# A change to a kernel

A Trainium2 kernel in raw Bass. Each change is traced through the code before it is run; then its result is given, and at the end why.

## The inputs

From the reference program:

~~~python
kernel_name = 'mk_metaformer_d2_conv_nchw256_r4_7bec02'
~~~

The reference program's inputs, by name, type and shape:

~~~text
x: float32 [16, 64, 16, 16]
L0_conv_w_qkv: float32 [768, 64]
L0_conv_w_out: float32 [64, 256]
L0_conv_b_out: float32 [64]
L0_ffn_W_gat: float32 [64, 16]
L0_ffn_att_src: float32 [4, 4]
L0_ffn_att_dst: float32 [4, 4]
L0_ffn_b_gat: float32 [16]
L0_ffn_ln_gamma: float32 [16]
L0_ffn_ln_beta: float32 [16]
L0_ffn_W1: float32 [4, 64, 128]
L0_ffn_b1: float32 [4, 128]
L0_ffn_W2: float32 [4, 128, 64]
L0_ffn_b2: float32 [4, 64]
L0_ffn_edge_index: int32 [2, 262144]
L1_conv_W_qkv: float32 [384, 64]
L1_conv_W_out: float32 [64, 128]
L1_conv_b_out: float32 [64]
L1_conv_g_norm: float32 [64]
L1_conv_g_out: float32 [64]
L1_ffn_Wg: float32 [64, 8]
L1_ffn_bg: float32 [8]
L1_ffn_W1: float32 [8, 64, 256]
L1_ffn_b1: float32 [8, 256]
L1_ffn_W2: float32 [8, 256, 64]
L1_ffn_b2: float32 [8, 64]
~~~

## The kernel

This version passes the check below. Parts that the changes do not touch are left out, as marked.

~~~python
from contextlib import ExitStack
import concourse.bass as bass
from concourse import mybir
F32 = mybir.dt.float32
BF16 = mybir.dt.bfloat16
I32 = mybir.dt.int32
ALU = mybir.AluOpType
ACT = mybir.ActivationFunctionType
X = mybir.AxisListType.X
RMAX = bass.bass_isa.ReduceOp.max
P = 128
B, C, HW = 16, 64, 256
NODES = B * HW
NT = NODES // P
QT = 8
NQ = NT // QT
QB = 4
HEADS, NE0 = 4, 4
F0 = HEADS * NE0
HID0 = 128
NE1, HID1 = 8, 256
NH1 = HID1 // P
RING = 8
# ... lines 24 to 32 left out
ITERS = GC // ITC
# ... lines 34 to 39 left out
G0 = NODES // XT0 // ITERS
OT = XT0 // P
LO = NODES // P
FV = F0 + HEADS
FS = HEADS + F0
FD = 2 * HEADS
FH = FV // 2
HEAD_DIM = 32
LN_C_EPS, LN_T_EPS, LN_EPS, RMS_EPS = 1e-6, 1e-5, 1e-5, 1e-12
SLOPE = 0.2
def metaformer(nc, ins, table_s, table_d, out):
    (x, w_qkv0, w_out0, b_out0, W_gat, att_src, att_dst, b_gat, ln_gamma, ln_beta, W1_0, b1_0, W2_0, b2_0,
     edges, w_qkv1, w_out1, b_out1, g_norm, g_out, Wg, bg, W1_1, b1_1, W2_1, b2_1) = ins
    with ExitStack() as ctx:
        def sb(name, shape, dt=F32):
            return ctx.enter_context(nc.sbuf_tensor(name, shape, dt))
        sems = {}
        def sem(name):
            if name not in sems:
                sems[name] = ctx.enter_context(nc.semaphore(name))
            return sems[name]
        PS = ctx.enter_context(nc.psum_tensor("PS", [P, 8, 512], F32))
        ident = sb("ident", [P, P])
        ident_b = sb("ident_b", [P, P], BF16)
        zeros = sb("zeros", [P, FH * LO])
        ones = sb("ones", [3, P], BF16)
        b2row = sb("b2row", [3, NE0 * C])
        b2bias = sb("b2bias", [3, NE0 * C], BF16)
        iota_i = sb("iota_i", [P, P], I32)
# ... lines 69 to 75 stand in the diff
        wqkv1 = sb("wqkv1", [P, 3, C])
        wo0 = sb("wo0", [C, 256])
        wo1 = sb("wo1", [C, P])
        b1r0 = sb("b1r0", [NE0, P])
        b1r1 = sb("b1r1", [NE1 * NH1, P])
        wkvT0 = sb("wkvT0", [C, 512])
        wqkvT1 = sb("wqkvT1", [C, 384])
        cols = sb("cols", [P, 3 * C + NE0 + NE1 * NH1])
        woT0 = cols[:, 0:2 * C].rearrange("p (g c) -> p g c", g=2)
        woT1 = cols[:, 2 * C:3 * C].rearrange("p (g c) -> p g c", g=1)
        b1c0 = cols[:, 3 * C:3 * C + NE0]
        b1c1 = cols[:, 3 * C + NE0:]
# ... lines 88 to 91 left out
        w2_0 = sb("w2_0", [HID0, NE0, C])
        b2x3 = sb("b2x3", [3 * NE1, C])
        b2s = sb("b2s", [3 * NE1, 3, C], BF16)
        pick = sb("pick", [3 * NE1, NE1, P], BF16)
# ... lines 96 to 99 left out
        gparts = sb("gparts", [P, NT, 3, NE1], BF16)
# ... lines 101 to 103 left out
        bo1 = sb("bo1", [P, C])
# ... lines 105 to 107 left out
        xt = sb("xt", [P, NT, C])
        xn = sb("xn", [P, NT, C])
        sq = sb("sq", [P, NT, C])
        num = sb("num", [P, 2, NT, FV])
        red = sb("red", [P, 8, NT])
# ... lines 113 to 118 left out
        big = sb("big", [P, 12800])
# ... lines 120 to 139 left out
        gT = wide[0:3 * NE1, 6144:8192].bitcast(BF16)
# ... lines 141 to 163 left out
        last = sb("last", [P, FS])
# ... lines 165 to 170 left out
        nod = sb("nod", [P, 6, NT, HEADS])
        cnt = sb("cnt", [P, NT])
        sc = sb("sc", [P, 4, NT, NE1])
        hid0 = xn[:, 0:XT0 * NE0 // C, :].rearrange("p t c -> p (t c)").rearrange("p (e n) -> p e n", e=NE0)
        block = ctx.enter_context(nc.Block())
# ... lines 176 to 182 stand in the diff
            a = ap.unsqueeze(axis)
            shape = list(a.shape)
            shape[axis] = n
            return a.broadcast_to(shape)
        def nth(it, a):
            return it * NB + (a + 1)
        def row(v, n=P):
            return v.unsqueeze(0).broadcast_to([n, v.shape[0]])
        @block.sync
        def _(sp):
# ... lines 193 to 204 left out
            ):
                sp.dma_start(dst, src).then_inc(sem("conv_weights_in"), 16)
# ... lines 207 to 217 left out
            ):
                sp.dma_start(dst, src).then_inc(sem("ffn0_weights_in"), 16)
# ... lines 220 to 226 left out
            ):
                sp.dma_start(dst, src).then_inc(sem("layer1_weights_in"), 16)
# ... lines 229 to 234 left out
            sp.dma_start(last[:, :], table_s[NODES - 1:NODES, :].broadcast_to([P, FS])).then_inc(sem("last_in"), 16)
            sp.wait_ge(sem("sums_read"), 1)
            for h in range(2):
                sp.dma_start(w1_1[C * h:C * (h + 1), :].rearrange("p (e n) -> p e n", e=NE1),
# ... lines 239 to 244 left out
                             ob[0:C, 512 * q:512 * (q + 1)].rearrange("c (b n) -> c b n", b=2)).then_inc(sem("y_out"), 16)
            sp.wait_ge(sem("y_out"), 128)
# ... lines 247 to 264 stand in the diff
                                        base=-NE1 * k, pattern=[[-1, NE1], [0, P]], channel_multiplier=1)\
                    .then_inc(sem("pick_steps"), 1)
            def split_weights():
# ... lines 268 to 272 left out
                def split(src, n, parts, r0, r1):
                    split_step(nc.gpsimd.tensor_copy(parts[0], src))
                    split_step(nc.gpsimd.tensor_tensor(r0, src, parts[0], ALU.subtract))
                    split_step(nc.gpsimd.tensor_copy(parts[1], r0))
                    split_step(nc.gpsimd.tensor_tensor(r1, r0, parts[1], ALU.subtract))
                    split_step(nc.gpsimd.tensor_copy(parts[2], r1))
                pool.wait_ge(sem("layer1_weights_in"), 144)
                n3 = 3 * NE1
                split(b2x3[:, :], C, [b2s[:, k, :] for k in range(3)], rsc[0:n3, 0, 0:C], rsc[0:n3, 1, 0:C])
                split(wg[:, :], NE1, [wg_s[:, k, :] for k in range(3)], rsc[:, 0, 0:NE1], rsc[:, 1, 0:NE1])
                split_step(nc.gpsimd.tensor_copy(wg_s[C:P, 2, :], wg_s[C:P, 0, :]))
                pool.wait_ge(sem("experts1_in"), 48)
                for k in range(4):
                    cs = slice(512 * k, 512 * (k + 1))
# ... lines 287 to 303 stand in the diff
            nc.gpsimd.partition_all_reduce(gmax[:, 1, :], gmax[:, 0, :], P, RMAX).then_inc(sem("score_all"), 1)
            def gathers(it, t):
# ... lines 306 to 325 left out
            with nc.gpsimd.If(left > 0):
                with nc.gpsimd.Fori(0, REST) as g:
                    pool.wait_ge(sem("decoded"), g + 2)
                    nc.gpsimd.sem_inc(sem("staging_seen"), 1)
                    with nc.gpsimd.Fori(0, ITERS) as t:
# ... lines 331 to 349 stand in the diff
            nc.scalar.copy(cols[:, 0:3 * C], PS[:, 6, 0:3 * C]).then_inc(sem("weights_made"), 1)
            nc.scalar.copy(cols[:, 3 * C:], PS[:, 6, 3 * C:3 * C + NE0 + NE1 * NH1]).then_inc(sem("weights_made"), 1)
            def channel_major(stage, scale=None):
                for k in range(8):
                    act.wait_ge(sem(f"{stage}_turned"), k + 1)
                    src = PS[0:C, 6 + k % 2, :]
                    dst = xc[:, 512 * k:512 * (k + 1)]
                    if scale is None:
                        ins = nc.scalar.copy(dst, src)
                    else:
                        ins = nc.scalar.activation(dst, src, ACT.Copy, scale=scale)
                    ins.then_inc(sem(f"{stage}_xc"), 1)
            def pixel_softmax(L, G, yscale=1.0):
                N = NQ * G
                for u in range(N + 1):
                    if u < N:
# ... lines 366 to 369 left out
                        for b in range(QB):
                            bank = 2 * (u % 2) + b // 2
                            nc.scalar.activation(ek[:, u % 2, HW * b:HW * (b + 1)],
                                                 PS[:, bank, HW * (b % 2):HW * (b % 2 + 1)],
                                                 ACT.Exp, bias=nmx[:, u, b:b + 1],
                                                 accum_out=ksum[:, g, QB * q + b:QB * q + b + 1])\
                                .then_inc(sem(f"{L}_kexp"), 1)
                    if u >= 1:
# ... lines 378 to 382 left out
                        nc.scalar.copy(ekt[:, v % 2, 4:8, :], PS[:, 5, :].rearrange("p (t n) -> p t n", n=P))\
                            .then_inc(sem(f"{L}_ekt_a"), 1)
                        act.wait_ge(sem(f"{L}_ymade"), v + 1)
                        nc.scalar.activation(Ys[L == "c1"][:, g, QB * q:QB * (q + 1), :],
                                             PS[0:C, 6, :].rearrange("p (b n) -> p b n", n=P), ACT.Copy, scale=yscale)\
                            .then_inc(sem(f"{L}_yv"), 1)
            channel_major("ln0")
            pixel_softmax("c0", 2)
            for h in range(2):
# ... lines 392 to 404 stand in the diff
                for a in range(NB):
                    edge_exps(t, a)
# ... lines 407 to 419 stand in the diff
                with nc.scalar.Fori(0, REST) as g:
                    with nc.scalar.Fori(0, ITERS) as t:
                        for a in range(NB):
# ... lines 423 to 428 stand in the diff
                nc.scalar.activation(qe(u), qe(u), ACT.Exp).then_inc(sem("q_exp"), 1)
                act.wait_ge(sem("q_turned"), u + 1)
                nc.scalar.copy(qc[:, 512 * u:512 * (u + 1)], PS[:, 2 + u % 2, :]).then_inc(sem("qc_made"), 1)
            pixel_softmax("c1", 1, gn1[:, 0:1])
# ... lines 433 to 438 stand in the diff
                    act.wait_ge(sem("xs_turned"), 2 * k + a + 1)
                    nc.scalar.copy(xst[:, a, 512 * k:512 * (k + 1)], turned(2 * k + a)).then_inc(sem("xst_made"), 1)
            act.wait_ge(sem("gate_in1"), 1)
            nc.scalar.activation(sc[:, 2, :, :], sc[:, 1, :, :], ACT.Exp).then_inc(sem("gate_exp1"), 1)
            for k in range(4):
                act.wait_ge(sem("g_turned"), k + 1)
                nc.scalar.copy(gT[:, 1024 * k:1024 * (k + 1)], gates_turned(k)).then_inc(sem("gT_made"), 1)
            for m in range(8 * NE1 * NH1):
                act.wait_ge(sem("h1_made"), m + 1)
                if m >= RING:
                    act.wait_ge(sem("h1_used"), m - RING + 1)
                k = m % (NE1 * NH1)
                nc.scalar.activation(ring[:, m % RING, :], PS[:, m % 3, :], ACT.Gelu,
                                     bias=b1c1[:, k:k + 1]).then_inc(sem("h1_gelu"), 1)
        @block.tensor
        def _(pe):
            mm, tr = nc.tensor.matmul, nc.tensor.transpose
            pe.wait_ge(sem("ident_made"), 1)
            pe.wait_ge(sem("x_in"), 16)
            for q in range(NQ):
                if q >= 2:
                    pe.wait_ge(sem("xt_made"), q - 1)
                for i in range(QT):
                    t = QT * q + i
                    ins = tr(PS[:, q % 2, C * i:C * (i + 1)], xc[:, P * t:P * (t + 1)], ident[0:C, 0:C])
                ins.then_inc(sem("xt_turned"), 1)
            pe.wait_ge(sem("conv_weights_in"), 128)
            for g in range(4):
                ins = tr(PS[0:C, 4, P * g:P * (g + 1)], wkv0[:, g, :], ident[:, :])
# ... lines 468 to 476 left out
            tr(PS[:, 6, 3 * C + NE0:3 * C + NE0 + n1], b1r1[:, :], ident[0:n1, 0:n1]).then_inc(sem("weights_turned"), 1)
            def channel_major(stage, first):
                for k in range(8):
                    pe.wait_ge(sem(f"{stage}_xn"), k // 2 + 1)
                    if k >= 2:
                        pe.wait_ge(sem(f"{stage}_xc"), k - 1)
# ... lines 483 to 486 left out
                    ins.then_inc(sem(f"{stage}_turned"), 1)
            def keys_of(L, G, wk, stage, u):
                q, g = u // G, u % G
                pe.wait_ge(sem(f"{stage}_xc"), 2 * q + 2)
# ... lines 491 to 513 left out
            def attention(L, G, wk, wv, wo, stage):
                N = NQ * G
# ... lines 516 to 558 left out
            for t in range(NT):
                ins = mm(PS[:, t // 16, W24 * (t % 16):W24 * (t % 16 + 1)], xc[:, P * t:P * (t + 1)], wgat[:, :],
# ... lines 561 to 566 left out
            for k in range(2):
                mm(PS[:, k, 0:FH * LO], zeros[:, 0:P], zeros[:, :], start=True, stop=False)
            mm(PS[:, 2, 0:LO], zeros[:, 0:P], zeros[:, 0:LO], start=True, stop=False).then_inc(sem("sums_cleared"), 1)
            for name in ["prod_used"] * 2 + ["hist_used"] * HB:
# ... lines 571 to 577 stand in the diff
                                 start=False, stop=False, skip_group_check=True)
                ins.then_inc(sem("prod_used"), 1)
# ... lines 580 to 586 stand in the diff
                ins.then_inc(sem("hist_used"), 1)
            def hidden0(t, g, e):
                if e >= 2 or g >= 1:
                    pe.wait_ge(sem("h0_gelu"), t * (NE0 * G0) + (NE0 * g + e - 1))
                    nc.tensor.sem_inc(sem("h0_room"), 1)
                mm(PS[:, 3 + e % 2, 0:XT0], w1_0[:, e, :], xc[:, bass.ds(t * (XT0 * G0) + g * XT0, XT0)],
# ... lines 593 to 603 stand in the diff
                histogram(0, k)
# ... lines 605 to 617 stand in the diff
            with nc.tensor.If(left > 0):
                with nc.tensor.Fori(0, REST) as g:
# ... lines 620 to 622 left out
            for k in range(2):
                mm(PS[:, k, 0:FH * LO], zeros[:, 0:P], zeros[:, :], start=False, stop=True)
            mm(PS[:, 2, 0:LO], zeros[:, 0:P], zeros[:, 0:LO], start=False, stop=True)\
                .then_inc(sem("sums_made"), 1)
            channel_major("ln2", lambda: None)
# ... lines 628 to 655 left out
            for k in range(8):
                pe.wait_ge(sem("ln4_sum"), k // 2 + 1)
                if k >= 2:
                    pe.wait_ge(sem("x3_made"), k - 1)
# ... lines 660 to 663 left out
                for a in range(2):
# ... lines 665 to 667 left out
                    for i in range(4):
                        ins = tr(turned(j)[:, P * i:P * (i + 1)],
                                 xs[:, 4 * k + i, 2 * a:2 * a + 2, :].rearrange("p a c -> p (a c)"), ident_b[:, :])
# ... lines 671 to 674 left out
            for t in range(NT):
                for n, (a, k) in enumerate(PARTS):
# ... lines 677 to 692 stand in the diff
                    pe.wait_ge(sem("h1_gelu"), m - 2)
                for j, (a, w) in enumerate(PARTS):
# ... lines 695 to 706 stand in the diff
                    if n >= 2:
                        pe.wait_ge(sem("y_made"), n - 1)
                    for j in range(3):
                        mm(PS[0:C, 5 + n % 2, :], b2s[:, j, :], gT[:, 512 * n:512 * (n + 1)], start=(j == 0), stop=False)
                pe.wait_ge(sem("h1_gated"), m + 1)
                ins = mm(PS[0:C, 5 + n % 2, :], w2_1[:, k // NH1, k % NH1, :], ring[:, m % RING, :],
# ... lines 713 to 724 stand in the diff
            steps = [0]
            def then(ins):
                steps[0] += 1
                ins.then_inc(sem("dve_steps"), 1)
                dve.wait_ge(sem("dve_steps"), steps[0])
            for g in range(4):
                s = slice(32 * g, 32 * g + 32)
                if g == 0:
# ... lines 733 to 739 stand in the diff
            V.tensor_copy(ident_b[:, :], ident[:, :]).then_inc(sem("ident_b_made"), 1)
            for a in range(RB):
# ... lines 742 to 754 left out
            def decode(col):
# ... lines 756 to 765 left out
                yield V.tensor_scalar(dhi[:, :], k, -1.0, None, ALU.add)
                yield V.tensor_copy(dlo[:, :], lo_i)
            DECODE_STEPS = 8
            def edges_ready():
                V.tensor_reduce(flagf[:, 0:1], rows, X, ALU.max).then_inc(sem("rest_max"), 1)
# ... lines 771 to 774 left out
            def histogram_indices():
                raw = key2.bitcast(I32)
                then(V.tensor_scalar(raw, ebi[:, 1, :], P - 1, None, ALU.bitwise_and))
# ... lines 778 to 809 stand in the diff
            then(V.scalar_tensor_tensor(out=rows, in0=src_i, scalar=float(NODES), in1=dst_i, op0=ALU.mult, op1=ALU.add))
            then(V.scalar_tensor_tensor(out=key2, in0=dst_i, scalar=float(NODES) - 0.5, in1=live, op0=ALU.is_lt,
                                        op1=ALU.mult))
            then(V.scalar_tensor_tensor(out=rows, in0=rows, scalar=1.0, in1=key2, op0=ALU.add, op1=ALU.mult))
            def pixel_attention(L, G, between=lambda u: None):
                N = NQ * G
                for u in range(N + 3):
                    if u < N:
                        dve.wait_ge(sem(f"{L}_kmade"), u + 1)
                        V.tensor_reduce(nmx[:, u, :], PS[:, 2 * (u % 2):2 * (u % 2) + 2, :]
                                        .rearrange("p a (b n) -> p (a b) n", n=HW), X, ALU.max,
# ... lines 821 to 829 left out
                    if 2 <= u <= N + 1:
# ... lines 831 to 833 left out
                        V.tensor_tensor(ctxT[:, g, QB * q:QB * (q + 1), :],
                                        PS[:, 7, :].rearrange("p (b n) -> p b n", n=P), bc(blocks[:, :], 1, QB),
                                        ALU.mult).then_inc(sem(f"{L}_ctx"), 1)
                    if u >= 3:
# ... lines 838 to 845 left out
                        V.tensor_tensor(T[:, g, QB * q:QB * (q + 1), :],
                                        PS[:, 4, 0:QB * C].rearrange("p (b n) -> p b n", n=C),
                                        bc(r, 2, C), ALU.mult).then_inc(sem(f"{L}_t"), 1)
# ... lines 849 to 853 left out
            def add_attention(q):
                dve.wait_ge(sem("c0_out"), q + 1)
                T8 = slice(QT * q, QT * (q + 1))
                then(V.tensor_tensor(xt[:, T8, :], xt[:, T8, :], PS[:, q, :].rearrange("p (t c) -> p t c", c=C), ALU.add))
            dve.wait_ge(sem("ffn0_weights_in"), 144)
            then(V.tensor_tensor(attm[:, :, :], attr[:, :, :], bc(wgat[:, HEADS:FS], 1, 2), ALU.mult))
# ... lines 860 to 866 stand in the diff
            then(V.tensor_tensor(b2rest, b2row[:, :], b2parts[:, 0, :], ALU.subtract))
            then(V.tensor_copy(b2parts[:, 1, :], b2rest))
            then(V.tensor_tensor(b2parts[:, 2, :], b2rest, b2parts[:, 1, :], ALU.subtract))
            then(V.tensor_scalar(b2bias[:, :], b2parts[:, 0, :], ident[0:3, 0:1], None, ALU.mult))
            for k in range(1, 3):
                ins = V.scalar_tensor_tensor(out=b2bias[:, :], in0=b2parts[:, k, :], scalar=ident[0:3, k:k + 1],
                                             in1=b2bias[:, :], op0=ALU.mult, op1=ALU.add)
# ... lines 874 to 878 left out
            for k in range(2):
                src = PS[:, k, 0:16 * W24].rearrange("p (t f) -> p t f", f=W24)
                V.tensor_copy(tab_s[:, 16 * k:16 * (k + 1), :], src[:, :, 0:FS]).then_inc(sem("tables_read"), 1)
                V.tensor_copy(tab_d[:, 16 * k:16 * (k + 1), 0:HEADS], src[:, :, FS:W24]).then_inc(sem("tables_read"), 1)
# ... lines 883 to 887 left out
            V.scalar_tensor_tensor(out=tab_d[:, :, HEADS:FD], in0=nod[:, 4, :, :], scalar=SLOPE, in1=nod[:, 4, :, :],
                                   op0=ALU.mult, op1=ALU.max).then_inc(sem("tables_made"), 1)
            dve.wait_ge(sem("rest_all"), 1)
            V.tensor_scalar(flagi[:, :], flagf[:, 1:2], 0.5, None, ALU.is_gt).then_inc(sem("flag_made"), 1)
# ... lines 892 to 907 left out
            def one_hots(t, k):
# ... lines 909 to 911 left out
                V.tensor_tensor(hist_hi[h], bc(dhi_h[:, bass.ds(c, HC)], 1, P), iota_h[:, :, :],
                                ALU.is_equal).then_inc(sem("hist_made"), 1)
                V.tensor_tensor(hist_lo[h], bc(dlo_h[:, bass.ds(c, HC)], 1, LO), iota_h[:, 0:LO, :],
                                ALU.is_equal).then_inc(sem("hist_made"), 1)
            def edge_block(it, t, with_hist):
# ... lines 917 to 921 left out
                    dve.wait_ge(sem("dve_edge"), it * EDGE_STEPS + n[0])
# ... lines 923 to 929 stand in the diff
                    step(V.scalar_tensor_tensor(out=e2, in0=e1, scalar=SLOPE, in1=e1, op0=ALU.mult, op1=ALU.max))
# ... lines 931 to 937 left out
                    step(V.tensor_tensor(one_hi[:, b, :, :], bc(dhi[:, bass.ds(c0, EB)], 2, P), bc(iota[:, :], 1, EB),
                                         ALU.is_equal))
                    step(V.tensor_tensor(one_lo[:, b, :, :], bc(dlo[:, bass.ds(c0, EB)], 2, LO),
# ... lines 941 to 943 left out
                    V.tensor_tensor(v[:, :, 0:F0].rearrange("p j (h e) -> p j h e", e=NE0),
                                    gs[:, r, :, HEADS:FS].rearrange("p j (h e) -> p j h e", e=NE0),
                                    bc(v[:, :, F0:FV], 3, NE0), ALU.mult).then_inc(sem("rows_used"), 1)
# ... lines 947 to 989 left out
            tmp = num[:, 1, :, 0:F0]
            then(V.tensor_tensor(agg, agg, bc(gat_rows[:, 0, :], 1, NT), ALU.add))
            then(V.tensor_reduce(red[:, 0, :], agg, X, ALU.add))
            then(V.tensor_scalar(red[:, 1, :], red[:, 0, :], -1.0 / F0, None, ALU.mult))
            then(V.tensor_tensor(agg, agg, bc(red[:, 1, :], 2, F0), ALU.add))
            then(V.tensor_tensor(tmp, agg, agg, ALU.mult))
            then(V.tensor_reduce(red[:, 0, :], tmp, X, ALU.add))
            V.tensor_scalar(red[:, 2, :], red[:, 0, :], 1.0 / F0, LN_EPS, ALU.mult, ALU.add).then_inc(sem("gat_var"), 1)
            dve.wait_ge(sem("gat_rstd"), 1)
            then(V.tensor_tensor(agg, agg, bc(red[:, 3, :], 2, F0), ALU.mult))
            then(V.tensor_tensor(agg, agg, bc(gat_rows[:, 1, :], 1, NT), ALU.mult))
# ... lines 1001 to 1014 stand in the diff
                dve.wait_ge(sem(f"gate_exp{n}"), 1)
                then(V.scalar_tensor_tensor(out=sc[:, 2, :, 0:N], in0=sc[:, 3, :, 0:N], scalar=1.5,
                                            in1=sc[:, 2, :, 0:N], op0=ALU.is_lt, op1=ALU.mult))
                then(V.tensor_reduce(red[:, 5, :], sc[:, 2, :, 0:N], X, ALU.add))
                then(V.reciprocal(red[:, 6, :], red[:, 5, :]))
                g = sc[:, 3, :, 0:N]
                then(V.tensor_tensor(g, sc[:, 2, :, 0:N], bc(red[:, 6, :], 2, N), ALU.mult))
                if parts:
                    then(V.tensor_copy(gparts[:, :, 0, :], g))
                    then(V.tensor_tensor(sc[:, 1, :, :], g, gparts[:, :, 0, :], ALU.subtract))
# ... lines 1025 to 1033 stand in the diff
            def add_experts(q):
                T8 = slice(QT * q, QT * (q + 1))
                then(V.tensor_tensor(xt[:, T8, :], xt[:, T8, :], sq[:, T8, :], ALU.add))
# ... lines 1037 to 1048 stand in the diff
                    dve.wait_ge(sem("q_turned"), u - 3)
                src = PS[:, u % 2, :].rearrange("p (k d) -> p k d", d=HEAD_DIM)
                then(V.tensor_reduce(red[:, 4, 0:16], src, X, ALU.max))
                V.tensor_tensor(qe(u), src, bc(red[:, 4, 0:16], 2, HEAD_DIM), ALU.subtract).then_inc(sem("q_shifted"), 1)
                dve.wait_ge(sem("q_exp"), u + 1)
                then(V.tensor_reduce(red[:, 5, 0:16], qe(u), X, ALU.add))
                then(V.reciprocal(red[:, 6, 0:16], red[:, 5, 0:16]))
                V.tensor_tensor(qe(u), qe(u), bc(red[:, 6, 0:16], 2, HEAD_DIM), ALU.mult).then_inc(sem("q_soft"), 1)
            pixel_attention("c1", 1)
# ... lines 1058 to 1066 stand in the diff
                dve.wait_ge(sem("z_scaled"), q + 1)
# ... lines 1068 to 1074 stand in the diff
                dve.wait_ge(sem("ln4_xn"), q + 1)
                V.tensor_copy(xs[:, T8, 2, :], xn[:, T8, :])
                then(V.tensor_copy(xs[:, T8, 0, :], xn[:, T8, :]))
                then(V.tensor_tensor(sq[:, T8, :], xn[:, T8, :], xs[:, T8, 0, :], ALU.subtract))
                then(V.tensor_copy(xs[:, T8, 1, :], sq[:, T8, :]))
                V.tensor_tensor(xs[:, T8, 3, :], sq[:, T8, :], xs[:, T8, 1, :], ALU.subtract).then_inc(sem("xs_made"), 1)
# ... lines 1081 to 1087 stand in the diff
                V.tensor_tensor(y, y, PS[0:C, 5 + n % 2, :], ALU.add).then_inc(sem("y_made"), 1)
            for m in range(8 * NE1 * NH1):
                dve.wait_ge(sem("h1_gelu"), m + 1)
                dve.wait_ge(sem("g_spread"), m // NH1 + 1)
                h = ring[:, m % RING, :]
                V.tensor_tensor(h, h, PS[:, 3 + (m // NH1) % 2, :], ALU.mult).then_inc(sem("h1_gated"), 1)
                n, k = m // (NE1 * NH1), m % (NE1 * NH1)
                if n >= 1 and k == 6 or m == 8 * NE1 * NH1 - 1:
                    last_sum(n - 1 if m < 8 * NE1 * NH1 - 1 else n)
def leaky_steps(V, dst, tmp, a, b, guard):
    return (lambda: V.tensor_tensor(tmp, a, b, ALU.add),
# ... lines 1099 to 1120 left out
~~~

## The check

Each version is built for the chip and then run in the instruction-level simulator with its race detector on. The run must end, and the outputs must be finite and agree with the reference within bounds. A version can fail by a data race, a semaphore race, a deadlock, NaN or inf, wrong values, a read of memory that it has not written, or a refusal by the build. The simulator fills memory that was never written with NaN and refuses most reads of bytes that still belong to an earlier tile. The race detector takes semaphore waits and drains, with what follows from them, as order. Queue order serves between TensorE's matmuls and transposes, except in the row-tile case below; on another engine it does not order a compute instruction's write after an earlier compute instruction's read, whatever the distance. It also counts as data races, when nothing orders them, two engines on one PSUM bank and 32-partition quadrant, reads included; two matmuls from different row tiles of one tiling mode into one bank and quadrant; and two Pool instructions in which different Q7 cores both read or both write the same 16 partitions, the cores being counted from each operand's start partition. A wait on an engine's compute instruction covers its earlier compute instructions. Most reads of SBUF or PSUM bytes last written under another tensor's name are refused, padding included.

## Change 1, to the kernel above

~~~diff
--- before.py
+++ after.py
@@ -69,7 +69,6 @@
         iota = sb("iota", [P, P])
         iota_h = sb("iota_h", [P, P, HC], BF16)
         blocks = sb("blocks", [P, P])
-        before = sb("before", [P, NE1, NE1])
         mhalf = sb("mhalf", [P, NT])
         wkv0 = sb("wkv0", [P, 4, C])
         wq0 = sb("wq0", [P, 2, C])
@@ -176,7 +175,7 @@
         def turned(j):
             return PS[:, 2 + j % 4, 0:256].bitcast(BF16)
         def gates_turned(k):
-            return PS[0:3 * NE1, k % 2, :].bitcast(BF16)
+            return PS[0:3 * NE1, 5 + k % 2, :].bitcast(BF16)
         def qe(u):
             return big[:, 4096 + 512 * (u % 4):4096 + 512 * (u % 4 + 1)].rearrange("p (k d) -> p k d", d=HEAD_DIM)
         def bc(ap, axis, n):
@@ -247,18 +246,15 @@
         @block.gpsimd
         def _(pool):
             nc.gpsimd.memset(ident[:, :], 0.0).then_inc(sem("const0"), 1)
-            nc.gpsimd.memset(before[:, :, :], 1.0).then_inc(sem("const0"), 1)
             nc.gpsimd.iota(iota_i[:, :], [[1, P]], base=0, channel_multiplier=0).then_inc(sem("const0"), 1)
             nc.gpsimd.memset(zeros[:, :], 0.0).then_inc(sem("zeros_made"), 1)
             nc.gpsimd.memset(ones[:, :], 1.0).then_inc(sem("ones_made"), 1)
             nc.gpsimd.memset(pick[:, :, :], 0.0).then_inc(sem("pick_steps"), 1)
             nc.gpsimd.memset(keys[:, GC + EC:], 0.0).then_inc(sem("pad_made"), 1)
             nc.gpsimd.memset(mhalf[:, :], -0.5).then_inc(sem("zeros_made"), 1)
-            pool.wait_ge(sem("const0"), 3)
+            pool.wait_ge(sem("const0"), 2)
             nc.gpsimd.affine_select(out=ident[:, :], in_=ident[:, :], compare_op=ALU.not_equal, fill=1.0, base=0,
                                     pattern=[[-1, P]], channel_multiplier=1).then_inc(sem("ident_made"), 1)
-            nc.gpsimd.affine_select(out=before[:, :, :], in_=before[:, :, :], compare_op=ALU.is_gt, fill=0.0, base=0,
-                                    pattern=[[1, NE1], [-1, NE1]], channel_multiplier=0).then_inc(sem("before_made"), 1)
             for k in range(3):
                 pool.wait_ge(sem("pick_steps"), k + 1)
                 nc.gpsimd.affine_select(out=pick[:, :, :], in_=pick[:, :, :], compare_op=ALU.not_equal, fill=1.0,
@@ -287,17 +283,31 @@
                     split(w1_1[:, cs], 512, [w1s[:, j, cs] for j in range(3)], rsc[:, 0, :], rsc[:, 1, :])
                     split_step(nc.gpsimd.tensor_copy(w1s[C:P, 2, cs], w1s[C:P, 0, cs]))
                 nc.gpsimd.memset(rsc[:, 0, 0:1], 0.0).then_inc(sem("weights_split"), 1)
-            def inverse_roots(stage, q):
-                pool.wait_ge(sem(f"{stage}_var"), q + 1)
-                nc.gpsimd.tensor_tensor(red[:, 3, QT * q:QT * (q + 1)], red[:, 2, QT * q:QT * (q + 1)], mhalf[:, 0:QT],
-                                        ALU.pow).then_inc(sem(f"{stage}_rstd"), 1)
+            ps = [0]
+            def root_step(ins):
+                ps[0] += 1
+                ins.then_inc(sem("root_steps"), 1)
+                pool.wait_ge(sem("root_steps"), ps[0])
+            def inverse_roots(stage, scale, eps, then_rms=False):
+                tt = nc.gpsimd.tensor_tensor
+                for q in range(NQ):
+                    pool.wait_ge(sem(f"{stage}_sq"), q + 1)
+                    ss, var, r, w = (red[:, k, QT * q:QT * (q + 1)] for k in (0, 2, 3, 4))
+                    root_step(nc.gpsimd.tensor_scalar(var, ss, scale, eps, ALU.mult, ALU.add))
+                    last = tt(r, var, mhalf[:, 0:QT], ALU.pow)
+                    if then_rms:
+                        root_step(last)
+                        root_step(tt(w, r, r, ALU.mult))
+                        root_step(tt(w, w, ss, ALU.mult))
+                        root_step(nc.gpsimd.tensor_scalar(w, w, 1.0, RMS_EPS, ALU.mult, ALU.add))
+                        root_step(tt(w, w, mhalf[:, 0:QT], ALU.pow))
+                        last = tt(r, r, w, ALU.mult)
+                    last.then_inc(sem(f"{stage}_rstd"), 1)
             pool.wait_ge(sem("zeros_made"), 2)
-            for q in range(NQ):
-                inverse_roots("ln0", q)
+            inverse_roots("ln0", 1.0 / C, LN_C_EPS)
             pool.wait_ge(sem("conv_weights_in"), 128)
             nc.gpsimd.tensor_tensor(xt[:, :, :], xt[:, :, :], bc(bo0[:, :], 1, NT), ALU.add).then_inc(sem("bias_added"), 1)
-            for q in range(NQ):
-                inverse_roots("ln1", q)
+            inverse_roots("ln1", 1.0 / C, LN_T_EPS)
             pool.wait_ge(sem("rest_max"), 1)
             nc.gpsimd.partition_all_reduce(flagf[:, 1:2], flagf[:, 0:1], P, RMAX).then_inc(sem("rest_all"), 1)
             pool.wait_ge(sem("score_max"), 1)
@@ -331,19 +341,23 @@
                         gathers((g + 1) * ITERS + t, t)
             pool.wait_ge(sem("gat_var"), 1)
             nc.gpsimd.tensor_tensor(red[:, 3, :], red[:, 2, :], mhalf[:, :], ALU.pow).then_inc(sem("gat_rstd"), 1)
-            for stage in ("ln2", "ln2r"):
-                for q in range(NQ):
-                    inverse_roots(stage, q)
+            inverse_roots("ln2", 1.0 / C, LN_C_EPS, then_rms=True)
             split_weights()
-            for stage in ("ln3r", "ln4"):
-                for q in range(NQ):
-                    inverse_roots(stage, q)
+            inverse_roots("ln3r", 1.0, RMS_EPS)
+            inverse_roots("ln4", 1.0 / C, LN_T_EPS)
         @block.scalar
         def _(act):
             for q in range(NQ):
                 act.wait_ge(sem("xt_turned"), q + 1)
                 nc.scalar.copy(xt[:, QT * q:QT * (q + 1), :],
                                PS[:, q % 2, :].rearrange("p (t c) -> p t c", c=C)).then_inc(sem("xt_made"), 1)
+            def squares(stage):
+                for q in range(NQ):
+                    act.wait_ge(sem(f"{stage}_centred"), q + 1)
+                    for t in range(QT * q, QT * (q + 1)):
+                        ins = nc.scalar.activation(sq[:, t, :], xn[:, t, :], ACT.Square, accum_out=red[:, 0, t:t + 1])
+                    ins.then_inc(sem(f"{stage}_sq"), 1)
+            squares("ln0")
             act.wait_ge(sem("weights_turned"), 3)
             nc.scalar.copy(wkvT0[:, :], PS[0:C, 4, :]).then_inc(sem("weights_made"), 1)
             nc.scalar.copy(wqkvT1[:, :], PS[0:C, 5, 0:384]).then_inc(sem("weights_made"), 1)
@@ -392,13 +406,14 @@
                 act.wait_ge(sem("c0_mmade"), h + 1)
                 nc.scalar.copy(MT[:, 8 * h:8 * (h + 1), :], PS[0:C, 6 + h, :].rearrange("p (b n) -> p b n", n=C))\
                     .then_inc(sem("c0_mt"), 1)
+            squares("ln1")
             channel_major("ln1")
             for k in range(2):
                 act.wait_ge(sem("node_scores"), k + 1)
                 nc.scalar.activation(nod[:, 2 + k, :, :], nod[:, k, :, :], ACT.Exp).then_inc(sem("node_exps"), 1)
             def edge_exps(it, a):
                 act.wait_ge(sem("edge_scores"), nth(it, a))
-                act.wait_ge(sem("const0"), 3)
+                act.wait_ge(sem("const0"), 2)
                 nc.scalar.activation(val[:, a % 2, :, F0:FV], es[:, a % 2, 2, :, :], ACT.Exp)\
                     .then_inc(sem("edge_exps"), 1)
             with nc.scalar.Fori(0, ITERS) as t:
@@ -407,13 +422,13 @@
                     g, part = a * G0 // NB, a % (NB // G0)
                     for e in range(2 * part, 2 * part + 2) if part < 2 else ():
                         act.wait_ge(sem("h0_made"), t * (NE0 * G0) + (NE0 * g + e + 1))
-                        act.wait_ge(sem("const0"), 3)
+                        act.wait_ge(sem("const0"), 2)
                         nc.scalar.activation(hid0[:, e, :], PS[:, 3 + e % 2, 0:XT0], ACT.Gelu,
                                              bias=b1c0[:, e:e + 1]).then_inc(sem("h0_gelu"), 1)
                     for i in range(OT) if part == 2 else ():
                         act.wait_ge(sem("o0_made"), t * (OT * G0) + (OT * g + i + 1))
                         nc.scalar.copy(wide[:, bass.ds(t * (XT0 * 2 * G0) + (g * OT + i) * (NE0 * C), NE0 * C)],
-                                       PS[:, 5 + i % 2, 0:NE0 * C]).then_inc(sem("oute_made"), 1)
+                                       PS[:, 5 + i % 3, 0:NE0 * C]).then_inc(sem("oute_made"), 1)
             act.wait_ge(sem("flag_made"), 1)
             left = nc.scalar.value_load(flagi[0:1, 0:1], min_val=0, max_val=1)
             with nc.scalar.If(left > 0):
@@ -423,6 +438,7 @@
                             edge_exps((g + 1) * ITERS + t, a)
             act.wait_ge(sem("gate_in0"), 1)
             nc.scalar.activation(sc[:, 2, :, 0:NE0], sc[:, 1, :, 0:NE0], ACT.Exp).then_inc(sem("gate_exp0"), 1)
+            squares("ln2")
             channel_major("ln2", gn1[:, 0:1])
             for u in range(8):
                 act.wait_ge(sem("q_shifted"), u + 1)
@@ -433,6 +449,8 @@
             def copy_out(k):
                 act.wait_ge(sem("x3_turned"), k + 1)
                 nc.scalar.copy(ob[0:C, 512 * k:512 * (k + 1)], PS[0:C, k % 2, :]).then_inc(sem("x3_made"), 1)
+            squares("ln3r")
+            squares("ln4")
             for k in range(8):
                 copy_out(k)
                 for a in range(2):
@@ -571,7 +589,7 @@
                 mm(PS[:, 7, 0:P], zeros[:, 0:P], zeros[:, 0:P], start=True, stop=True).then_inc(sem(name), 1)
             def scatter(it, a):
                 pe.wait_ge(sem("prod_made"), nth(it, a))
-                pe.wait_ge(sem("const0"), 3)
+                pe.wait_ge(sem("const0"), 2)
                 for j in range(EB):
                     for k in range(2):
                         ins = mm(PS[:, k, 0:FH * LO], one_hi[:, a % 2, j, :], prod[:, a % 2, j, FH * k:FH * (k + 1), :],
@@ -580,7 +598,7 @@
             def histogram(it, k):
                 h = (k + HP) % HB
                 pe.wait_ge(sem("hist_made"), it * (2 * HI) + 2 * (k + HP + 1))
-                pe.wait_ge(sem("const0"), 3)
+                pe.wait_ge(sem("const0"), 2)
                 for c in range(HC):
                     ins = mm(PS[:, 2, 0:LO], hist_hi[h][:, :, c], hist_lo[h][:, :, c],
                              start=False, stop=False, skip_group_check=True)
@@ -593,11 +611,11 @@
                    start=True, stop=True).then_inc(sem("h0_made"), 1)
             def second0(t, g, i):
                 pe.wait_ge(sem("h0_gelu"), t * (NE0 * G0) + NE0 * (g + 1))
-                if i >= 2 or g >= 1:
-                    pe.wait_ge(sem("oute_made"), t * (OT * G0) + (OT * g + i - 1))
-                mm(PS[:, 5 + i % 2, 0:NE0 * C], ones[:, :], b2bias[:, :], start=True, stop=False, skip_group_check=True)
+                if i >= 3 or g >= 1:
+                    pe.wait_ge(sem("oute_made"), t * (OT * G0) + (OT * g + i - 2 if i >= 3 else OT * g))
+                mm(PS[:, 5 + i % 3, 0:NE0 * C], ones[:, :], b2bias[:, :], start=True, stop=False, skip_group_check=True)
                 for e in range(NE0):
-                    ins = mm(PS[:, 5 + i % 2, C * e:C * (e + 1)], hid0[:, e, P * i:P * (i + 1)], w2_0[:, e, :],
+                    ins = mm(PS[:, 5 + i % 3, C * e:C * (e + 1)], hid0[:, e, P * i:P * (i + 1)], w2_0[:, e, :],
                              start=False, stop=(e == NE0 - 1), skip_group_check=True)
                 ins.then_inc(sem("o0_made"), 1)
             for k in range(-HP, 0):
@@ -605,13 +623,13 @@
             with nc.tensor.Fori(0, ITERS) as t:
                 for a in range(NB):
                     g, part = a * G0 // NB, a % (NB // G0)
-                    for n in range(2):
-                        hidden0(t, g, 2 * part + n) if part < 2 else second0(t, g, n)
+                    for n in range(2) if part < 2 else ():
+                        hidden0(t, g, 2 * part + n)
+                    for n in range(OT) if part == 2 else ():
+                        second0(t, g, n)
                     for k in range(HB):
                         histogram(t, a * HB + k)
                     scatter(t, a)
-                    for n in range(2, OT) if part == 2 else ():
-                        second0(t, g, n)
                 pe.wait_ge(sem("oute_made"), t * (OT * G0) + OT * G0)
             pe.wait_ge(sem("flag_made"), 1)
             left = nc.tensor.value_load(flagi[0:1, 0:1], min_val=0, max_val=1)
@@ -677,16 +695,6 @@
                     ins = mm(PS[:, 7, NE1 * t:NE1 * (t + 1)], xst[:, a, P * t:P * (t + 1)], wg_s[:, k, :],
                              start=(n == 0), stop=(n == 2))
             ins.then_inc(sem("logits_made"), 1)
-            pe.wait_ge(sem("gates1"), 1)
-            pe.wait_ge(sem("x3_made"), 8)
-            for k in range(4):
-                if k >= 2:
-                    pe.wait_ge(sem("gT_made"), k - 1)
-                for i in range(8):
-                    ins = tr(gates_turned(k)[:, P * i:P * (i + 1)],
-                             gparts[:, 8 * k + i, :, :].rearrange("p a e -> p (a e)"), ident_b[:, :])
-                ins.then_inc(sem("g_turned"), 1)
-            pe.wait_ge(sem("gT_made"), 4)
             def hidden1(m):
                 n, k = m // (NE1 * NH1), m % (NE1 * NH1)
                 if m >= 3:
@@ -695,12 +703,12 @@
                     ins = mm(PS[:, m % 3, :], w1s[:, w, P * k:P * (k + 1)], xst[:, a, 512 * n:512 * (n + 1)],
                              start=(j == 0), stop=(j == 2))
                 ins.then_inc(sem("h1_made"), 1)
-                if k % NH1 == 0:
-                    g = m // NH1
-                    if g >= 2:
-                        pe.wait_ge(sem("h1_gated"), NH1 * (g - 1))
-                    mm(PS[:, 3 + g % 2, :], pick[:, k // NH1, :], gT[:, 512 * n:512 * (n + 1)],
-                       start=True, stop=True).then_inc(sem("g_spread"), 1)
+            def spread(g):
+                if g >= 2:
+                    pe.wait_ge(sem("h1_gated"), NH1 * (g - 1))
+                n = g // NE1
+                mm(PS[:, 3 + g % 2, :], pick[:, g % NE1, :], gT[:, 512 * n:512 * (n + 1)],
+                   start=True, stop=True).then_inc(sem("g_spread"), 1)
             def second1(m):
                 n, k = m // (NE1 * NH1), m % (NE1 * NH1)
                 if k == 0:
@@ -713,12 +721,26 @@
                          start=False, stop=(k == NE1 * NH1 - 1))
                 ins.then_inc(sem("h1_used"), 1)
             M1 = 8 * NE1 * NH1
-            LAG = 4
-            for m in range(M1 + LAG):
-                if m < M1:
-                    hidden1(m)
-                if m >= LAG:
-                    second1(m - LAG)
+            pe.wait_ge(sem("x3_made"), 8)
+            for m in range(RING):
+                hidden1(m)
+            pe.wait_ge(sem("gates1"), 1)
+            for k in range(4):
+                if k >= 2:
+                    pe.wait_ge(sem("gT_made"), k - 1)
+                for i in range(8):
+                    ins = tr(gates_turned(k)[:, P * i:P * (i + 1)],
+                             gparts[:, 8 * k + i, :, :].rearrange("p a e -> p (a e)"), ident_b[:, :])
+                ins.then_inc(sem("g_turned"), 1)
+            pe.wait_ge(sem("gT_made"), 4)
+            for g in range(2):
+                spread(g)
+            for m in range(M1):
+                second1(m)
+                if m + RING < M1:
+                    hidden1(m + RING)
+                if m % NH1 == 1 and m // NH1 + 2 < M1 // NH1:
+                    spread(m // NH1 + 2)
         @block.vector
         def _(dve):
             V = nc.vector
@@ -733,7 +755,7 @@
                     then(V.memset(blocks[:, :], 0.0))
                 ins = V.memset(blocks[s, s], 1.0)
             then(ins)
-            dve.wait_ge(sem("const0"), 3)
+            dve.wait_ge(sem("const0"), 2)
             then(V.tensor_copy(iota[:, :], iota_i[:, :]))
             V.tensor_copy(iota_h[:, :, :], bc(iota[:, :], 2, HC)).then_inc(sem("iota_made"), 1)
             dve.wait_ge(sem("ident_made"), 1)
@@ -778,32 +800,26 @@
                 then(V.scalar_tensor_tensor(out=dhi_h[:, :], in0=live, scalar=256.0, in1=raw, op0=ALU.mult, op1=ALU.add))
                 then(V.tensor_scalar(raw, ebi[:, 1, :], 7, None, ALU.logical_shift_right))
                 then(V.tensor_copy(dlo_h[:, :], raw))
-            def sums(q, src):
+            def sums(q, src, stage):
                 T8 = slice(QT * q, QT * (q + 1))
                 then(V.tensor_reduce(red[:, 0, T8], src[:, T8, :], X, ALU.add))
                 then(V.tensor_scalar(red[:, 1, T8], red[:, 0, T8], -1.0 / C, None, ALU.mult))
-                then(V.tensor_tensor(xn[:, T8, :], src[:, T8, :], bc(red[:, 1, T8], 2, C), ALU.add))
-            def squares(q, src, stage, scale, eps):
-                T8 = slice(QT * q, QT * (q + 1))
-                then(V.tensor_tensor(sq[:, T8, :], src[:, T8, :], src[:, T8, :], ALU.mult))
-                then(V.tensor_reduce(red[:, 0, T8], sq[:, T8, :], X, ALU.add))
-                V.tensor_scalar(red[:, 2, T8], red[:, 0, T8], scale, eps, ALU.mult, ALU.add)\
-                    .then_inc(sem(f"{stage}_var"), 1)
+                V.tensor_tensor(xn[:, T8, :], src[:, T8, :], bc(red[:, 1, T8], 2, C), ALU.add)\
+                    .then_inc(sem(f"{stage}_centred"), 1)
             def scaled(q, stage, signal):
                 T8 = slice(QT * q, QT * (q + 1))
                 dve.wait_ge(sem(f"{stage}_rstd"), q + 1)
                 V.tensor_tensor(xn[:, T8, :], xn[:, T8, :], bc(red[:, 3, T8], 2, C), ALU.mult)\
                     .then_inc(sem(signal), 1)
-            def layer_norm(stage, eps, ready, signal=None, after=None):
+            def layer_norm(stage, ready, after=None):
                 for q in range(NQ):
                     ready(q)
                     if after:
                         after(q)
-                    sums(q, xt)
-                    squares(q, xn, stage, 1.0 / C, eps)
+                    sums(q, xt, stage)
                 for q in range(NQ):
-                    scaled(q, stage, signal or f"{stage}_xn")
-            layer_norm("ln0", LN_C_EPS, lambda q: dve.wait_ge(sem("xt_made"), q + 1))
+                    scaled(q, stage, f"{stage}_xn")
+            layer_norm("ln0", lambda q: dve.wait_ge(sem("xt_made"), q + 1))
             dve.wait_ge(sem("edges_in"), 16)
             src_i, dst_i = ebi[:, 0, :], ebi[:, 1, :]
             V.tensor_scalar(live, src_i, float(NODES - 1) - 0.5, None, ALU.is_lt)
@@ -860,7 +876,7 @@
             for k, c in ((0, 0), (1, FS)):
                 V.tensor_reduce(wgat[:, c:c + HEADS], attm[:, k, :].rearrange("p (h e) -> p h e", e=NE0), X, ALU.add)\
                     .then_inc(sem("wgat_made"), 1)
-            layer_norm("ln1", LN_T_EPS, add_attention)
+            layer_norm("ln1", add_attention)
             edges_ready()
             histogram_indices()
             then(V.tensor_copy(b2parts[:, 0, :], b2row[:, :]))
@@ -923,7 +939,7 @@
                 for a in range(NB):
                     b, r = a % 2, a % RB
                     dve.wait_ge(sem(f"rows_in{r}"), it * (32 * EB * NB // RB) + 32 * EB * (a // RB + 1))
-                    dve.wait_ge(sem("const0"), 3)
+                    dve.wait_ge(sem("const0"), 2)
                     e1, e2, e3 = (es[:, b, k, :, :] for k in range(3))
                     step(V.tensor_tensor(e1, gs[:, r, :, 0:HEADS], gd[:, r, :, 0:HEADS], ALU.add))
                     settle()
@@ -1001,14 +1017,17 @@
             then(V.tensor_tensor(agg, agg, bc(gat_rows[:, 2, :], 1, NT), ALU.add))
             then(V.tensor_reduce(sc[:, 0, :, 0:NE0], agg.rearrange("p t (h e) -> p t e h", e=NE0), X, ALU.add))
             then(V.tensor_scalar(sc[:, 0, :, 0:NE0], sc[:, 0, :, 0:NE0], 1.0 / HEADS, None, ALU.mult))
-            def gates(n, N, s1, s2, parts=False):
+            def gates(n, N, tmp, parts=False):
                 s = sc[:, 0, :, 0:N]
-                over = s1.rearrange("p (t e j) -> p t e j", e=N, j=N)
-                same = s2.rearrange("p (t e j) -> p t e j", e=N, j=N)
-                V.tensor_tensor(over, bc(s, 2, N), bc(s, 3, N), ALU.is_gt)
-                then(V.tensor_tensor(same, bc(s, 2, N), bc(s, 3, N), ALU.is_equal))
-                then(V.tensor_tensor(same, same, bc(before[:, 0:N, 0:N], 1, NT), ALU.mult))
-                then(V.tensor_tensor(over, over, same, ALU.add))
+                over = tmp.rearrange("p (t e j) -> p t e j", e=N, j=N)
+                for j in range(N):
+                    sj = s[:, :, j:j + 1]
+                    ins = V.tensor_tensor(over[:, :, 0:j + 1, j], sj.broadcast_to([P, NT, j + 1]), s[:, :, 0:j + 1],
+                                          ALU.is_gt)
+                    if j + 1 < N:
+                        ins = V.tensor_tensor(over[:, :, j + 1:, j], sj.broadcast_to([P, NT, N - 1 - j]),
+                                              s[:, :, j + 1:], ALU.is_ge)
+                then(ins)
                 then(V.tensor_reduce(sc[:, 3, :, 0:N], over, X, ALU.add))
                 then(V.tensor_reduce(red[:, 4, :], s, X, ALU.max))
                 V.tensor_tensor(sc[:, 1, :, 0:N], s, bc(red[:, 4, :], 2, N), ALU.subtract).then_inc(sem(f"gate_in{n}"), 1)
@@ -1025,9 +1044,8 @@
                     then(V.tensor_copy(gparts[:, :, 1, :], sc[:, 1, :, :]))
                     V.tensor_tensor(gparts[:, :, 2, :], sc[:, 1, :, :], gparts[:, :, 1, :], ALU.subtract)\
                         .then_inc(sem("gates1"), 1)
-            dve.wait_ge(sem("before_made"), 1)
             gate_tmp = num[:, :, :, :].rearrange("p a t f -> p (a t f)")
-            gates(0, NE0, gate_tmp[:, 0:512], gate_tmp[:, 512:1024])
+            gates(0, NE0, gate_tmp[:, 0:512])
             dve.wait_ge(sem("oute_made"), NT)
             then(V.tensor_tensor(oute[:, :, :, :], oute[:, :, :, :], bc(sc[:, 3, :, 0:NE0], 3, C), ALU.mult))
             then(V.tensor_reduce(sq[:, :, :], oute[:, :, :, :].rearrange("p t e c -> p t c e"), X, ALU.add))
@@ -1037,12 +1055,7 @@
             dve.wait_ge(sem("layer1_weights_in"), 144)
             then(V.tensor_scalar(gn1[:, :], gn1[:, :], float(C) ** 0.5, None, ALU.mult))
             then(V.tensor_scalar(go1[:, :], go1[:, :], float(C) ** 0.5, None, ALU.mult))
-            layer_norm("ln2", LN_C_EPS, add_experts, "ln2_centred")
-            for q in range(NQ):
-                dve.wait_ge(sem("ln2_centred"), q + 1)
-                squares(q, xn, "ln2r", 1.0, RMS_EPS)
-            for q in range(NQ):
-                scaled(q, "ln2r", "ln2_xn")
+            layer_norm("ln2", add_experts)
             for u in range(8):
                 dve.wait_ge(sem("q_made"), u + 1)
                 if u >= 4:
@@ -1058,9 +1071,8 @@
             for q in range(NQ):
                 dve.wait_ge(sem("c1_out"), q + 1)
                 T8 = slice(QT * q, QT * (q + 1))
-                then(V.tensor_tensor(xn[:, T8, :], PS[:, q, :].rearrange("p (t c) -> p t c", c=C),
-                                     bc(bo1[:, :], 1, QT), ALU.add))
-                squares(q, xn, "ln3r", 1.0, RMS_EPS)
+                V.tensor_tensor(xn[:, T8, :], PS[:, q, :].rearrange("p (t c) -> p t c", c=C),
+                                bc(bo1[:, :], 1, QT), ALU.add).then_inc(sem("ln3r_centred"), 1)
             for q in range(NQ):
                 scaled(q, "ln3r", "z_scaled")
             def add_attention1(q):
@@ -1068,7 +1080,7 @@
                 T8 = slice(QT * q, QT * (q + 1))
                 then(V.tensor_tensor(sq[:, T8, :], xn[:, T8, :], bc(go1[:, :], 1, QT), ALU.mult))
                 then(V.tensor_tensor(xt[:, T8, :], xt[:, T8, :], sq[:, T8, :], ALU.add))
-            layer_norm("ln4", LN_T_EPS, add_attention1, after=lambda q: V.memset(red[:, 7, 0:1], 0.0)
+            layer_norm("ln4", add_attention1, after=lambda q: V.memset(red[:, 7, 0:1], 0.0)
                        .then_inc(sem("ln4_sum"), 1))
             for q in range(NQ):
                 T8 = slice(QT * q, QT * (q + 1))
@@ -1081,7 +1093,7 @@
             dve.wait_ge(sem("logits_made"), 1)
             then(V.tensor_tensor(sc[:, 0, :, :], PS[:, 7, 0:NE1 * NT].rearrange("p (t e) -> p t e", e=NE1),
                                  bc(bgb[:, :], 1, NT), ALU.add))
-            gates(1, NE1, big[:, 0:2048], big[:, 2048:4096], parts=True)
+            gates(1, NE1, sq[:, :, :].rearrange("p t c -> p (t c)"), parts=True)
             def last_sum(n):
                 dve.wait_ge(sem("h1_used"), NE1 * NH1 * (n + 1))
                 y = ob[0:C, 512 * n:512 * (n + 1)]
~~~

### Trace

1. The diff in order:
- `before` (SBUF) goes, with its memset, its affine_select and `before_made`. `const0` now reaches 2, and its waits drop from 3 to 2.
- `gates_turned` moves from PSUM banks 0/1 to 5/6.
- Pool `inverse_roots` now derives variance and root from `red` row 0, waiting on `{stage}_sq`. It uses rows 2, 3, 4 and the new semaphore `root_steps`. The ln2 and ln2r stages merge through `then_rms`.
- ACT gains `squares` for ln0, ln1, ln2, ln3r and ln4, writing `sq` and `red[:, 0, t]`.
- `second0` output goes from two banks (5, 6) to three (5, 6, 7). All OT calls now stand before the histograms.
- PE tail: the gate transposes move behind the first eight `hidden1`, `spread` is split off, and the lag becomes RING = 8.
- DVE: `sums` increments `{stage}_centred`, DVE `squares` is gone, and `gates` uses one scratch and no `before`. The second call's scratch is `sq`.

2. `const0`: increments remain on `memset(ident)` and `iota(iota_i)`, which makes 2. The shown waits on pool, ACT, PE and DVE all ask for 2. The `before_made` wait is deleted with its producer. This closes.

3. Are `red` row 0 and `sq` ordered between DVE, ACT and Pool? For q = 0, DVE reduces into `red[:, 0, 0:8]`, settles through `then`, makes row 1, settles, then writes `xn` and increments `ln0_centred`. ACT waits for `centred >= 1` and writes eight accumulators and eight `sq` rows. The increment on the eighth covers the earlier seven. Pool waits for `ln0_sq >= 1`, then settles `var` by `root_step` before the power. DVE at q = 1 touches columns 8:16, which are disjoint. At q = 3 the columns are 24:32. `scaled` waits for `{stage}_rstd`, which is after Pool's last step. This closes.

4. Is the merged ln2 arithmetic right? With r = (ss/C + eps)^-0.5, the centred and scaled row has square sum ss·r². The code forms `w = r*r`, `w*ss`, adds RMS_EPS, raises to -0.5, and multiplies r by w. Each step is waited on. Row 4 was last used by `gates(0)` on DVE, which is ahead of `ln2_centred`. DVE's next use, `red[:, 4, 0:16]`, follows all four `ln2_rstd` waits. This closes.

5. Does `sq` clash in ln3r or ln4? `add_attention1(q)` writes `sq[:, T8]` after `z_scaled`. Each `scaled` waited for `ln3r_rstd`, which follows ACT's squares, so ACT's writes are ordered ahead. In ln4, ACT writes `sq` after `ln4_centred`. DVE writes a slice that ACT has written again only after the `ln4_rstd` waits; its `add_attention1` writes before them are to other, disjoint slices. `gates(1)` then reuses all 32·64 = 2048 elements, and 32·8·8 = 2048. It stands behind `logits_made`, which depends on `xs_made`. This closes.

6. Gate ties: `over[t, e, j]` for e ≤ j is s_j > s_e, and for e > j it is s_j ≥ s_e. An earlier index therefore wins a tie, as the removed product did. The last j skips the empty slice by `if j + 1 < N`. One `then` on the last instruction covers the earlier disjoint writes. This closes.

7. `second0` banks: for i = 3 the bank is 5 again, last used by i = 0, and the wait is OT·g + 1 copies, which includes i = 0. For g ≥ 1 and i < 3 the wait is OT·g, meaning all of the former group. The trip ends with a wait for OT·G0. ACT reads `5 + i % 3` too. Bank 7's earlier priming matmuls are on PE itself. Bank reuse closes.

8. Can the earlier `second0` calls block the edge loop? ACT runs `edge_exps(t, a)` before the `oute_made` copies at part 2. PE would now wait for those copies ahead of `histogram(t, a*HB + k)`. Whether DVE needs those histograms before it signals `edge_scores` stands in left-out lines of `edge_block` and `one_hots`. This stays undecided and no verdict rests on it.

9. PE tail. After `pe.wait_ge(sem("x3_made"), 8)` the new order is `for m in range(RING): hidden1(m)` and only then the transposes that increment `g_turned`. Inside `hidden1`, `if m >= 3:` leads to `pe.wait_ge(sem("h1_gelu"), m - 2)`.
- m = 0, 1, 2 write banks 0, 1, 2 and raise `h1_made` to 3 with no `h1_gelu` wait.
- m = 3 waits for `h1_gelu >= 1`.
- m = 7 would wait for `h1_gelu >= 5`.

10. Who raises `h1_gelu`? Only ACT's Gelu loop `for m in range(8 * NE1 * NH1)`, at the end of its stream. ACT's order there is unchanged by the diff: the `copy_out`/`xst_made` loop, `act.wait_ge(sem("gate_in1"), 1)`, the gate Exp, then `for k in range(4): act.wait_ge(sem("g_turned"), k + 1)` with the `gT_made` copies, then the Gelu loop. ACT must therefore see `g_turned >= 1` before the first Gelu.

11. Can `g_turned` rise otherwise? Its increment is on the transposes, which stand after `hidden1(7)` in PE's stream. PE's sequencer is held at `hidden1(3)` with `h1_gelu` = 0. The engines have their own instruction streams, as the Trainium skill's architecture page states, so a wait in one holds what follows it. The reorder window on the TensorE page only pulls LDWEIGHTS ahead, while MATMULs stay in program order. A transpose is a matmul, so it cannot pass the wait. The cycle is PE at `h1_gelu >= 1` against ACT at `g_turned >= 1`, and it is certain on every schedule.

12. In the passing order the transposes and `pe.wait_ge(sem("gT_made"), 4)` preceded all `hidden1`, so ACT was in its Gelu loop by then. Only PE was reordered.

13. Remaining places in the tail. Banks 5/6 of the gate transposes are read by ACT before `gT_made` reaches 4, ahead of `second1` writing them. `spread(g)` for g ≥ 2 waits for `h1_gated >= 2(g-1)`, which `second1(m)` at odd m has already required. These would be sound, but they lie behind the cycle.

14. Weighing: the normalisation rework, gate ranking and bank rotation close. The edge-loop order is undecided, and any trouble there would also be a cycle of waits. The cycle between `hidden1(3)` and the first `g_turned` wait needs no unseen line. The forecast is a hang, with PE and ACT waiting on each other.

Verdict before the run: it deadlocks (chance of passing: 2 in 100).

### Result

The version deadlocked.

~~~text
DeadlockException: Deadlock detected!
simulate(): machine quiescent with 52 timeline(s) still parked — deadlock:
  core 0 I-1767: parked on SemWait { wait: SyncWait { sync_type: semaphore, id: 195, ant_name: Some("g_turned"), wait_mode: sem_ge_imm, wait_value: Some(1), wait_reg: None }, receive_overhead_ns: 8 }
  core 0 I-4291: parked on SemWait { wait: SyncWait { sync_type: semaphore, id: 198, ant_name: Some("h1_gelu"), wait_mode: sem_ge_imm, wait_value: Some(1), wait_reg: None }, receive_overhead_ns: 29 }
[cut]
~~~

## Trying a fix

Steps 9 to 11 name this cycle. I-1767, at `g_turned` value 1, fits ACT before its Gelu loop; I-4291, at `h1_gelu` value 1, fits PE in `hidden1(3)`. ACT must run the first RING Gelus before the gate copies, preserving PE's early eight.

~~~diff
--- before.py
+++ after.py
@@ -459,8 +459,9 @@
             act.wait_ge(sem("gate_in1"), 1)
             nc.scalar.activation(sc[:, 2, :, :], sc[:, 1, :, :], ACT.Exp).then_inc(sem("gate_exp1"), 1)
-            for k in range(4):
-                act.wait_ge(sem("g_turned"), k + 1)
-                nc.scalar.copy(gT[:, 1024 * k:1024 * (k + 1)], gates_turned(k)).then_inc(sem("gT_made"), 1)
             for m in range(8 * NE1 * NH1):
+                if m == RING:
+                    for j in range(4):
+                        act.wait_ge(sem("g_turned"), j + 1)
+                        nc.scalar.copy(gT[:, 1024 * j:1024 * (j + 1)], gates_turned(j)).then_inc(sem("gT_made"), 1)
                 act.wait_ge(sem("h1_made"), m + 1)
                 if m >= RING:
~~~

The first eight Gelus need only `h1_made`, so `hidden1(7)` gets its five `h1_gelu` counts and PE reaches the transposes. ACT then copies the gates before Gelu 8, whose `h1_used` wait needs `second1(0)`. The steady loop closes by its counts. The new risk is that `ring` is written before the gates finish, and its placement is not printed; the scratch moved to `sq` suggests that this was provided for. Chance of passing: 86 in 100.

The patched version passed the check.

The run confirms that the order of waits closes and the outputs pass; no chip run was made. The patch cures the fault. "must run the first RING Gelus" is too strong: `hidden1(7)` waits for five. `h1_gelu` value 1 fits DVE's first wait too. The `ring` remark guessed at left-out lines. The Gelus still wait behind `gate_in1`. Moving the transposes behind `hidden1(2)`, which no `h1_gelu` wait precedes, would break the cycle on PE's side instead (not run).

## Why change 1 failed

Two engines deadlock when each stands at a wait whose increment lies behind the other's wait; one of the two must reach its increment first. This follows from the code and from the Trainium skill's architecture page: each engine has its own instruction stream, synchronised through semaphores.

Before the change, the transposes and `pe.wait_ge(sem("gT_made"), 4)` stood ahead of every `hidden1`. A chip would hang too (not run).

The trace in hindsight. Steps 9 to 11 decided it, and they hold. Recounted: `m - 2` is 1 at m = 3 and 5 at m = 7, and 32·64 = 32·8·8 = 2048.

Step 8 rested on left-out lines of the edge loop and gave no verdict. The patched version keeps that order unchanged, so its pass settles that doubt for the simulator. The same pass bears out steps 2 to 7 and 13 there, since those lines stand in it.

To carry over. When work on one engine is moved ahead of a hand-off to another, list the waits inside the moved calls and check that the other engine reaches their increments before its own wait on that hand-off.
